# A change to a kernel

A Trainium2 kernel in raw Bass. Each change is traced through the code before it is run; then its result is given, and at the end why.

## The inputs

From the reference program:

~~~python
kernel_name = 'mk_macaron_d1_jaxref_r8_33ab12'
_drawn_inputs = setup_inputs
def setup_inputs(seed: int=0):
    np.random.seed(seed)
    _w = jnp.asarray
    def _L0_attn_setup():
        import jax, jax.numpy as jnp
        import numpy as np
        B, N, D = (4, 512, 128)
        EPS = 1e-05
        key = jax.random.key(seed)
        kx, kq, kk, kv, ka, kg, ko = jax.random.split(key, 7)
        s = D ** (-0.5)
        return {'x': jax.random.normal(kx, (B, N, D), dtype=jnp.float32), 'gamma': jnp.ones((D,), dtype=jnp.float32), 'wq': jax.random.normal(kq, (D, D), dtype=jnp.float32) * s, 'wk': jax.random.normal(kk, (D, D), dtype=jnp.float32) * s, 'wv': jax.random.normal(kv, (D, D), dtype=jnp.float32) * s, 'wa': jax.random.normal(ka, (D, 2 * D), dtype=jnp.float32) * s, 'wg': jax.random.normal(kg, (D, D), dtype=jnp.float32) * s, 'wo': jax.random.normal(ko, (D, D), dtype=jnp.float32) * s}
    _L0_attn_in = _L0_attn_setup()
    def _L0_ffn_setup():
        import jax, jax.numpy as jnp
        import numpy as np
        BLOCK = 16
        _GRID = jnp.array([0.0, 0.5, 1.0, 1.5, 2.0, 3.0, 4.0, 6.0], dtype=jnp.float32)
        _MID = jnp.array([0.25, 0.75, 1.25, 1.75, 2.5, 3.5, 5.0], dtype=jnp.float32)
        def fp4_quant_dequant(x):
            shape = x.shape
            xb = x.reshape(shape[:-1] + (shape[-1] // BLOCK, BLOCK))
            scale = jnp.max(jnp.abs(xb), axis=-1, keepdims=True) / 6.0
            scale = jnp.maximum(scale, jnp.float32(1e-12))
            xn = xb / scale
            idx = jnp.searchsorted(_MID, jnp.abs(xn))
            q = _GRID[idx] * jnp.sign(xn) * scale
            return q.reshape(shape)
        def fp4_linear(x, w):
            xq = fp4_quant_dequant(x)
            wq = fp4_quant_dequant(w)
            return jnp.einsum('bsk,nk->bsn', xq, wq)
        key = jax.random.key(seed)
        k1, k2, k3, k4 = jax.random.split(key, 4)
        H, I = (128, 352)
        x = jax.random.normal(k1, (4, 512, H), dtype=jnp.float32)
        w_gate = jax.random.normal(k2, (I, H), dtype=jnp.float32) * 0.02
        w_up = jax.random.normal(k3, (I, H), dtype=jnp.float32) * 0.02
        w_down = jax.random.normal(k4, (H, I), dtype=jnp.float32) * 0.02
        return {'x': x, 'w_gate': w_gate, 'w_up': w_up, 'w_down': w_down}
    _L0_ffn_in = _L0_ffn_setup()
    _d = {'L0_attn_x': _L0_attn_in['x'], 'L0_attn_gamma': _L0_attn_in['gamma'], 'L0_attn_wq': _L0_attn_in['wq'], 'L0_attn_wk': _L0_attn_in['wk'], 'L0_attn_wv': _L0_attn_in['wv'], 'L0_attn_wa': _L0_attn_in['wa'], 'L0_attn_wg': _L0_attn_in['wg'], 'L0_attn_wo': _L0_attn_in['wo'], 'L0_ffn_w_gate': _L0_ffn_in['w_gate'], 'L0_ffn_w_up': _L0_ffn_in['w_up'], 'L0_ffn_w_down': _L0_ffn_in['w_down']}
    _x0 = _d['L0_attn_x']
    _d['L0_attn_x'] = jax.random.normal(jax.random.fold_in(jax.random.key(seed), 1), (8, 256, 128), dtype=_x0.dtype)
    del _x0
    return _d
def setup_inputs(seed=0):
    import zlib
    import numpy as np
    out = dict(_drawn_inputs(seed))
    spreads = {'L0_attn_gamma': (1.0, 0.2)}
    factors = {'L0_ffn_w_gate': 4.936, 'L0_ffn_w_up': 4.626, 'L0_ffn_w_down': 4.722}
    for name, (base, spread) in spreads.items():
        noise = np.random.default_rng([zlib.crc32(name.encode()), seed]).standard_normal(out[name].shape)
        drawn = base * np.exp(spread * noise) if base else spread * noise
        out[name] = jnp.asarray(drawn.astype(out[name].dtype))
    for name, factor in factors.items():
        out[name] = (out[name] * factor).astype(out[name].dtype)
    return out
~~~

## The kernel

This version passes the check below. Parts that the changes do not touch are left out, as marked.

~~~python
from contextlib import ExitStack
import concourse.bass as bass
import numpy as np
from concourse import mybir
ALU = mybir.AluOpType
ACT = mybir.ActivationFunctionType
AX = mybir.AxisListType
F32 = mybir.dt.float32
BF16 = mybir.dt.bfloat16
I32 = mybir.dt.int32
P = 128
BANK = 512
BLOCK = 16
# ... lines 14 to 26 left out
def macaron(nc, x, gamma, wq, wk, wv, wa, wg, wo, w_gate, w_up, w_down, out):
    B, N, D = x.shape
    I = w_gate.shape[0]
    assert D == P and N == 2 * P
    TILES = B * N // P
    PAIRS = TILES // 2
    PD = 2 * D
    PI = 2 * I
    QC = PD + PI
    QB = QC // BLOCK
    CH = [(c, min(P, I - c)) for c in range(0, I, P)]
    NCH = len(CH)
# ... lines 39 to 43 left out
    CHUNK = BANK
    CHUNKS = B * N // CHUNK
# ... lines 46 to 52 left out
    with ExitStack() as ctx:
        def sb(name, shape, dt=F32):
            return ctx.enter_context(nc.sbuf_tensor(name, shape, dt))
        def sem(name):
            return ctx.enter_context(nc.semaphore(name))
        psum = ctx.enter_context(nc.psum_tensor("psum", [P, 8, BANK], F32))
        x_tok = sb("x_tok", [P, TILES, D])
        ident = sb("ident", [P, P])
# ... lines 61 to 65 left out
        w_amax = sb("w_amax", [P, W_COLS // BLOCK])
        w_nscale = sb("w_nscale", [P, W_COLS // BLOCK])
        w_inv = sb("w_inv", [P, W_COLS // BLOCK])
        w_sq = sb("w_sq", [P, W_COLS], BF16)
        w_round = sb("w_round", [P, W_COLS])
        gate_T = sb("gate_T", [P, I])
        up_T = sb("up_T", [P, I])
        down_T = sb("down_T", [P, NCH, D])
        gamma_col = sb("gamma_col", [P, 1])
        gamma_s = sb("gamma_s", [P, 1])
        proj_raw = sb("proj_raw", [P, 6, D])
        proj_w = sb("proj_w", [P, 6, D])
        wo_sb = sb("wo_sb", [P, D])
# ... lines 79 to 87 left out
        q_nscale = sb("q_nscale", [P, 3, QB])
        q_inv = sb("q_inv", [P, 2, QB])
        q_val = sb("q_val", [P, 2, QC])
        q_round = sb("q_round", [P, 2, QC])
        q_fp4 = sb("q_fp4", [P, 2, QC])
        pre_T = sb("pre_T", [P, AHEAD, PD])
        xh_T = sb("xh_T", [P, 2, 2, NCH + 1, P])
        silu = sb("silu", [P, 2, 2, I])
        L = B * N
        a_T = sb("a_T", [P, AHEAD, PD])
# ... lines 98 to 115 left out
        GATE, UP, TT, SQ, DN = 0, 1, 3, 5, 7
        up_ps = psum[:, UP:UP + 2, 0:I]
        down_ps = psum[:, DN, 0:PD].rearrange("p (t d) -> p t d", d=D)
        sq_ps = psum[:, SQ:SQ + 2, :].rearrange("p b n -> p (b n)").bitcast(I32)
        A_RI, A_QK, A_VG = (0, 5), (1, 6), (2, 3)
        A_XT = 4
        W_RI, W_QK, W_VG = (0, 1), (2, 3), (4, 5)
        LOW, HIGH = (4, 1, 0, 3), (5, 6, 2, 7)
        OUT = HIGH
# ... lines 125 to 157 left out
        q_scaled = sem("q_scaled")
        q_inverse = sem("q_inverse")
        q_valued = sem("q_valued")
        q_squared = sem("q_squared")
        q_added = sem("q_added")
        q_rounded = sem("q_rounded")
        q_fp4ed = sem("q_fp4ed")
        q_turned = sem("q_turned")
        q_T_ready = sem("q_T_ready")
        gate_done = sem("gate_done")
        up_done = sem("up_done")
# ... lines 169 to 174 stand in the diff
        last_rounded = sem("last_rounded")
        last_fp4ed = sem("last_fp4ed")
        last_turned = sem("last_turned")
        last_T_ready = sem("last_T_ready")
        last_down = sem("last_down")
        last_out = sem("last_out")
        ffn_added = sem("ffn_added")
        a_normed = sem("a_normed")
# ... lines 183 to 218 left out
        attn_added = sem("attn_added")
        def pair_of(f, j):
            return f * PAIRS + j
# ... lines 222 to 225 left out
        def round_of_x(f, j):
            if j >= AHEAD:
                return round_of(f, j - AHEAD)
            return batch(f, [first <= j < first + n for first, n in BATCHES[f]].index(True))
        def cols_of(s):
            return (0 if s + AHEAD < PAIRS else PD), QC
        def q_slot(f, s):
            return (len(BATCHES[f]) + s) % 2
# ... lines 234 to 239 stand in the diff
            return slice(PD + t * I, PD + (t + 1) * I)
        def batch_bank(f, b):
            return TT + (b % 2 if f == 0 else 1)
        def norm_count(f, j):
            return 2 * (j // 2 + 1) + f * 2 * (CHUNKS + PAIRS)
        def blocks(ap):
            return ap.rearrange("p (b k) -> p b k", k=BLOCK)
        def spread(ap, n):
            return ap.unsqueeze(2).to_broadcast([P, n, BLOCK])
        block = ctx.enter_context(nc.Block())
        @block.sync
        def _(sp):
            for n in range(LOADS):
                sp.dma_start(x_tok[:, n * TL:(n + 1) * TL, :], x_v[:, n * TL:(n + 1) * TL, :]).then_inc(x_in[n], 16)
                if n == 0:
                    sp.dma_start(w_raw[:, NCH * D:(2 * NCH - 1) * D].rearrange("p (c k) -> p c k", k=D),
                                 w_up[0:(NCH - 1) * P, :].rearrange("(c p) k -> p c k", p=P)).then_inc(w_in, 16)
                    sp.dma_start(w_raw[0:REST, (2 * NCH - 1) * D:2 * NCH * D], w_up[(NCH - 1) * P:I, :]).then_inc(w_in, 16)
# ... lines 258 to 260 left out
            for n, w in enumerate((wq, wk, wv, wg)):
# ... lines 262 to 264 left out
            for i in range(LAST):
                sp.wait_ge(ffn_added, pair_of(1, i) + 1)
                sp.dma_start(out_v[:, 2 * i:2 * i + 2, :], x_tok[:, 2 * i:2 * i + 2, :]).then_inc(out_done, 16)
            sp.wait_ge(last_out, 1)
            sp.dma_start(out_v[:, 2 * LAST, :], x_tok[:, 2 * LAST, :]).then_inc(out_done, 16)
            sp.wait_ge(out_done, 16 * (PAIRS + 1))
        @block.tensor
        def _(pe):
            def turn_batch(f, b):
                q, (first, n) = batch(f, b), BATCHES[f][b]
                pe.wait_ge(q_fp4ed, q + 1)
                wait(pe, q_T_ready, q)
                if f > 0:
                    pe.wait_ge(y_ready, 1)
                for k in range(2 * n):
                    mm = nc.tensor.transpose(psum[:, batch_bank(f, b), k * P:(k + 1) * P], q_fp4[:, b % 2, k * D:(k + 1) * D],
                                             ident[:, :])
                mm.then_inc(q_turned, 1)
            def turn(f, s):
                q, slot = round_of(f, s), q_slot(f, s)
                carried = s + AHEAD - PAIRS
                pe.wait_ge(q_fp4ed, q + 1)
                pe.wait_ge(q_T_ready, q)
                if f == 0 and carried >= 0:
                    pe.wait_ge(a_normed, 2 * carried + 2)
                    wait(pe, a_T_ready, carried)
                if f > 0 and s == 0:
                    pe.wait_ge(y_ready, 4)
                for t in range(2):
                    if f == 0 or carried < 0:
                        nc.tensor.transpose(psum[:, TT + t, NCH * P:(NCH + 1) * P], q_fp4[:, slot, t * D:(t + 1) * D], ident[:, :])
                    for c, (at, n) in enumerate(CH):
                        mm = nc.tensor.transpose(psum[0:n, TT + t, c * P:(c + 1) * P],
                                                 q_fp4[:, slot, PD + t * I + at:PD + t * I + at + n], ident[:, :])
                mm.then_inc(q_turned, 1)
            def x_T(j, t):
                if j < AHEAD:
                    return pre_T[:, j, t * P:(t + 1) * P]
                return xh_T[:, j % 2, t, NCH, :]
            def gate_mm(f, j, t):
                if t == 0:
                    pe.wait_ge(q_T_ready, round_of_x(f, j) + 1)
                    if f > 0 and j == 0:
                        pe.wait_ge(y_ready, 3)
                wait(pe, silu_ready, 2 * pair_of(f, j) + t)
                nc.tensor.matmul(psum[:, GATE, 0:I], x_T(j, t), gate_T[:, :], start=True, stop=True).then_inc(gate_done, 1)
            def up_mm(f, j):
                wait(pe, hid_ready, pair_of(f, j))
                if f > 0 and j == 0:
                    pe.wait_ge(y_ready, 2)
                    pe.wait_ge(attn_added, 3)
                for t in range(2):
                    mm = nc.tensor.matmul(psum[:, UP + t, 0:I], x_T(j, t), up_T[:, :], start=True, stop=True)
                mm.then_inc(up_done, 1)
            def down_mm(f, s):
                pe.wait_ge(q_T_ready, round_of(f, s) + 1)
                wait(pe, ffn_added, pair_of(f, s))
                if f > 0 and s == 0:
                    pe.wait_ge(attn_added, 4)
                for t in range(2):
                    for c, (at, n) in enumerate(CH):
                        mm = nc.tensor.matmul(psum[:, DN, t * D:(t + 1) * D], xh_T[0:n, s % 2, t, c, :], down_T[0:n, c, :],
                                              start=(c == 0), stop=(c == NCH - 1))
                mm.then_inc(down_ready, 1)
            def turn_down_weights():
                pe.wait_ge(w_fp4ed, 3)
                for c, (at, n) in enumerate(CH):
                    mm = nc.tensor.transpose(psum[0:n, DN, c * P:(c + 1) * P],
                                             w_raw[:, GU_COLS + at:GU_COLS + at + n], ident[:, :])
                mm.then_inc(w_turned, 1)
            def turn_a(i):
                pe.wait_ge(a_normed, 2 * i + 2)
                wait(pe, a_T_ready, i)
                for t in range(2):
                    at = (2 * i + t) * D
                    mm = nc.tensor.transpose(psum[:, A_XT, t * P:(t + 1) * P], a_norm[:, at:at + D], ident[:, :])
                mm.then_inc(a_turned, 1)
            def project_part(bank, i, weights):
                for half, w in enumerate(weights):
                    mm = nc.tensor.matmul(psum[:, bank[i % 2], half * N:(half + 1) * N], proj_w[:, w, :],
                                          a_T[:, i % AHEAD, :], start=True, stop=True)
                return mm
            def project_ri(i):
                pe.wait_ge(a_T_ready, i + 1)
                if i == 0:
                    pe.wait_ge(proj_ready, 1)
                    pe.wait_ge(silu_ready, 2 * PAIRS)
                if i == 1:
                    pe.wait_ge(q_rounded, FIRST_ROUND[1])
# ... lines 354 to 361 left out
            def project_vg(i):
                if i == 1:
                    pe.wait_ge(q_T_ready, FIRST_ROUND[1])
# ... lines 365 to 368 left out
            def project_x(c):
                pe.wait_ge(scanned, 2 * c + 2)
                nc.tensor.matmul(psum[:, OUT[c], :], ident[:, :],
                                 x_tok[:, c * CHUNK_TILES:(c + 1) * CHUNK_TILES, :].rearrange("p t d -> p (t d)"),
                                 start=True, stop=False, skip_group_check=True)
            def project_out(c):
                pe.wait_ge(y_ready, c + 1)
                for t in range(CHUNK_TILES):
                    at = c * CHUNK + t * P
                    mm = nc.tensor.matmul(psum[:, OUT[c], t * D:(t + 1) * D], y_out[:, at:at + P], wo_sb[:, :],
                                          start=False, stop=True, skip_group_check=True)
                mm.then_inc(attn_out, 1)
            def ffn_step(f, s):
                if s + 3 < PAIRS:
                    up_mm(f, s + 3)
                turn(f, s)
                if s + 3 < PAIRS:
                    gate_mm(f, s + 3, 1)
                down_mm(f, s)
                if s + 4 < PAIRS:
                    gate_mm(f, s + 4, 0)
            def turn_weights(m):
                for c, (at, n) in enumerate(CH):
                    mm = nc.tensor.transpose(psum[:, (GATE, UP)[m], at:at + n],
                                             w_raw[0:n, (m * NCH + c) * D:(m * NCH + c + 1) * D], ident[0:n, 0:n])
                mm.then_inc(w_turned, 1)
            pe.wait_ge(ident_ready, 1)
            pe.wait_ge(w_inverse, 1)
            for n in range(36):
                nc.tensor.transpose(psum[:, DN, 0:P], ident[:, :], ident[:, :])
# ... lines 399 to 409 left out
            up_mm(0, 0)
            gate_mm(0, 1, 0)
            gate_mm(0, 1, 1)
            up_mm(0, 1)
# ... lines 414 to 416 left out
            up_mm(0, 2)
# ... lines 418 to 420 left out
            for n in range(12):
                nc.tensor.transpose(psum[:, DN, 0:P], ident[:, :], ident[:, :])
# ... lines 423 to 427 left out
            turn(0, PAIRS - 2)
            project_ri(1)
            project_qk(1)
            turn(0, PAIRS - 1)
            project_ri(2)
            down_mm(0, PAIRS - 2)
# ... lines 434 to 437 left out
            down_mm(0, PAIRS - 1)
# ... lines 439 to 448 left out
            pe.wait_ge(gate_copied, PAIRS)
            pe.wait_ge(qk_copied, PAIRS)
            for c in range(CHUNKS - 1):
                project_x(c)
                project_out(c)
            turn_batch(1, 0)
            gate_mm(1, 0, 0)
            up_mm(1, 0)
# ... lines 457 to 470 stand in the diff
                pe.wait_ge(last_fp4ed, t + 1)
                pe.wait_ge(q_rounded, LAST_ROUND)
                for c, (at, n) in enumerate(CH):
# ... lines 474 to 485 stand in the diff
                    mm = nc.tensor.matmul(psum[:, LAST_DN[t], 0:D], xh_T[0:n, LAST % 2, t, c, :], down_T[0:n, c, :],
                                          start=(c == 0), stop=(c == NCH - 1))
                mm.then_inc(last_down, 1)
        @block.scalar
        def _(act):
            def square_weights(n, a, b):
                act.wait_ge(w_valued, n)
                nc.scalar.activation(w_sq[:, a:b], w_raw[:, a:b], ACT.Square, scale=SQUARE_SCALE).then_inc(w_squared, 1)
            def turned_weights(m):
                act.wait_ge(w_turned, m + 1)
                nc.scalar.copy((gate_T, up_T)[m][:, :], psum[:, (GATE, UP)[m], 0:I]).then_inc(w_ready, 1)
            def down_weights():
                act.wait_ge(w_turned, 3)
                nc.scalar.copy(down_T[:, 0:NCH - 1, :], psum[:, DN, 0:(NCH - 1) * P].rearrange("p (c n) -> p c n", n=D)
                               ).then_inc(w_ready, 1)
                nc.scalar.copy(down_T[0:REST, NCH - 1, :], psum[0:REST, DN, (NCH - 1) * P:NCH * P]).then_inc(w_ready, 1)
            def norm_x(f, j, slot, at):
                act.wait_ge(norm_ready, norm_count(f, j))
                for t in range(2):
                    tile = 2 * j + t
                    nc.scalar.activation(q_in[:, slot, at + t * D:at + (t + 1) * D], x_tok[:, tile, :], ACT.Identity,
                                         scale=norm_scale[:, tile:tile + 1], bias=norm_shift[:, tile:tile + 1]
                                         ).then_inc(x_normed, 1)
            def square_batch(f, b):
                q, n = batch(f, b), BATCHES[f][b][1] * PD
                act.wait_ge(q_valued, q + 1)
                wait(act, q_rounded, q - 1)
                if f > 0:
                    act.wait_ge(attn_added, b + 1)
                nc.scalar.activation(sq_ps[:, b % 2 * CHUNK:b % 2 * CHUNK + n], q_val[:, b % 2, 0:n], ACT.Square,
                                     scale=FOURTH_SCALE).then_inc(q_squared, 1)
            def square(f, s):
                q, (lo, hi) = round_of(f, s), cols_of(s)
                act.wait_ge(q_valued, q + 1)
                act.wait_ge(q_rounded, q)
                nc.scalar.activation(sq_ps[:, lo:hi], q_val[:, q_slot(f, s), lo:hi], ACT.Square,
                                     scale=FOURTH_SCALE).then_inc(q_squared, 1)
            def copy_batch(f, b):
                first, n = BATCHES[f][b]
                act.wait_ge(q_turned, batch(f, b) + 1)
                nc.scalar.copy(pre_T[:, first:first + n, :].rearrange("p j n -> p (j n)"), psum[:, batch_bank(f, b), 0:n * PD]
                               ).then_inc(q_T_ready, 1)
            def copy(f, s):
                act.wait_ge(q_turned, round_of(f, s) + 1)
                n = NCH + 1 if s + AHEAD < PAIRS else NCH
                nc.scalar.copy(xh_T[:, s % 2, :, 0:n, :].rearrange("p t c k -> p t (c k)"), psum[:, TT:TT + 2, 0:n * P]
                               ).then_inc(q_T_ready, 1)
            def silu_gate(f, j, t):
                act.wait_ge(gate_done, 2 * pair_of(f, j) + t + 1)
                wait(act, hid_ready, pair_of(f, j) - 1)
                nc.scalar.activation(silu[:, j % 2, t, :], psum[:, GATE, 0:I], ACT.Silu).then_inc(silu_ready, 1)
            def norm_a(i):
                act.wait_ge(norm_ready, 2 * (CHUNKS + i + 1))
                slot = q_slot(0, PAIRS - AHEAD + i)
                for t in range(2):
                    tile = 2 * i + t
                    out = q_fp4[:, slot, t * D:(t + 1) * D] if i < AHEAD else a_norm[:, tile * D:(tile + 1) * D]
                    nc.scalar.activation(out, x_tok[:, tile, :], ACT.Identity, scale=norm_scale[:, tile:tile + 1],
                                         bias=norm_shift[:, tile:tile + 1]).then_inc(a_normed, 1)
            def copy_a(i):
                if i < AHEAD:
                    act.wait_ge(q_turned, round_of(0, PAIRS - AHEAD + i) + 1)
                    turned = psum[:, TT:TT + 2, NCH * P:(NCH + 1) * P]
                else:
                    act.wait_ge(a_turned, i - AHEAD + 1)
                    wait(act, vg_done, i - AHEAD + 1)
                    turned = psum[:, A_XT, 0:PD].rearrange("p (t k) -> p t k", t=2)
                nc.scalar.copy(a_T[:, i % AHEAD, :].rearrange("p (t k) -> p t k", t=2), turned).then_inc(a_T_ready, 1)
# ... lines 554 to 559 left out
            def take_qk(i):
                act.wait_ge(qk_done, i + 1)
                nc.scalar.copy(qk[:, :, i * N:(i + 1) * N], psum[:, A_QK[i % 2], :].rearrange("p (h n) -> p h n", h=2)
                               ).then_inc(qk_copied, 1)
            def take_gate(i):
                act.wait_ge(vg_done, i + 1)
                nc.scalar.copy(gate[:, i * N:(i + 1) * N], psum[:, A_VG[i % 2], N:2 * N]).then_inc(gate_copied, 1)
            def magnitude(i):
                at = slice(i * N, (i + 1) * N)
# ... lines 569 to 571 left out
            def norm_later(f, s):
                if s + AHEAD < PAIRS:
                    norm_x(f, s + AHEAD, q_slot(f, s), 0)
            def ffn_step(f, s):
                copy(f, s)
                if f == 0 and s + AHEAD >= PAIRS:
                    copy_a(s + AHEAD - PAIRS)
                if s + 3 < PAIRS:
                    silu_gate(f, s + 3, 1)
                if s + 4 < PAIRS:
                    silu_gate(f, s + 4, 0)
                if f == 0 and 0 <= s + AHEAD + 1 - PAIRS < AHEAD:
                    norm_a(s + AHEAD + 1 - PAIRS)
                if s + 2 < PAIRS:
                    square(f, s + 2)
            act.dma_start(w_raw[:, 0:(NCH - 1) * D].rearrange("p (c k) -> p c k", k=D),
                          w_gate[0:(NCH - 1) * P, :].rearrange("(c p) k -> p c k", p=P)).then_inc(w_in, 16)
            act.dma_start(w_raw[0:REST, (NCH - 1) * D:NCH * D], w_gate[(NCH - 1) * P:I, :]).then_inc(w_in, 16)
# ... lines 590 to 618 left out
            silu_gate(0, 2, 1)
            norm_later(0, 2)
            silu_gate(0, 3, 0)
            square(0, 1)
# ... lines 623 to 629 left out
            copy(0, PAIRS - 2)
# ... lines 631 to 635 left out
            copy(0, PAIRS - 1)
# ... lines 637 to 664 left out
            def turn_fraction(c):
                at = slice(c * CHUNK, (c + 1) * CHUNK)
# ... lines 667 to 675 left out
                if c == 3:
                    act.wait_ge(kv_ready, PAIRS)
                    act.wait_ge(ffn_added, PAIRS)
# ... lines 679 to 684 left out
            def waves(c):
                at = slice(c * CHUNK, (c + 1) * CHUNK)
# ... lines 687 to 692 left out
            def silu_late(c):
                at = slice(c * CHUNK, (c + 1) * CHUNK)
# ... lines 695 to 713 left out
            def x_back(c):
                act.wait_ge(attn_out, c + 1)
                nc.scalar.copy(x_tok[:, c * CHUNK_TILES:(c + 1) * CHUNK_TILES, :].rearrange("p t d -> p (t d)"),
                               psum[:, OUT[c], :]).then_inc(attn_added, 1)
            x_back(0)
            norm_x(1, 0, 0, 0)
            norm_x(1, 1, 0, PD)
            x_back(1)
            square_batch(1, 0)
            norm_x(1, 2, 1, 0)
            norm_x(1, 3, 1, PD)
            x_back(2)
            copy_batch(1, 0)
            square_batch(1, 1)
# ... lines 728 to 741 stand in the diff
            norm_later(1, 3)
            for s in range(LAST - 2):
                ffn_step(1, s)
            copy(1, LAST - 2)
            act.wait_ge(hid_ready, 2 * PAIRS)
            for t in range(2):
# ... lines 748 to 754 stand in the diff
                nc.scalar.copy(xh_T[:, LAST % 2, t, 0:NCH, :].rearrange("p c k -> p (c k)"), psum[:, SQ + t, 0:NCH * P]
                               ).then_inc(last_T_ready, 1)
            act.wait_ge(last_out, 2)
            act.dma_start(out_v[:, 2 * LAST + 1, :], x_tok[:, 2 * LAST + 1, :]).then_inc(out_done, 16)
        @block.gpsimd
        def _(pool):
            def layer_norm_scale(f, c):
                n = CHUNK_TILES
                at = slice(c * n, (c + 1) * n)
                turned = f * CHUNKS + c + 1
# ... lines 765 to 767 left out
                nc.gpsimd.tensor_scalar(norm_shift[:, at], mean_var[:, at, 0], -1.0, None, ALU.mult).then_inc(mean_turned, 1)
# ... lines 769 to 772 left out
                nc.gpsimd.tensor_tensor(norm_shift[:, at], norm_shift[:, at], norm_scale[:, at], ALU.mult
                                        ).then_inc(norm_ready, 1)
            def value(q, slot, lo, hi):
                n = (hi - lo) // BLOCK
                pool.wait_ge(q_inverse, q + 1)
                nc.gpsimd.tensor_tensor(blocks(q_val[:, slot, lo:hi]), blocks(q_in[:, slot, lo:hi]),
                                        spread(q_inv[:, slot, lo // BLOCK:hi // BLOCK], n), ALU.mult).then_inc(q_valued, 1)
            def fp4(q, slot, lo, hi):
                n = (hi - lo) // BLOCK
                pool.wait_ge(q_rounded, q + 1)
                pool.wait_ge(q_scaled, 2 * q + 2)
                wait(pool, q_turned, q - 1)
                nc.gpsimd.tensor_tensor(blocks(q_fp4[:, slot, lo:hi]), blocks(q_round[:, slot, lo:hi]),
                                        spread(q_nscale[:, q % 3, lo // BLOCK:hi // BLOCK], n), ALU.mult).then_inc(q_fp4ed, 1)
            def w_value(n, a, b):
                pool.wait_ge(w_inverse, n)
                nc.gpsimd.tensor_tensor(blocks(w_raw[:, a:b]), blocks(w_raw[:, a:b]),
                                        spread(w_inv[:, a // BLOCK:b // BLOCK], (b - a) // BLOCK), ALU.mult
                                        ).then_inc(w_valued, 1)
            def down_fp4():
# ... lines 793 to 795 left out
                nc.gpsimd.tensor_tensor(blocks(w_raw[:, a:b]), blocks(w_round[:, a:b]),
                                        spread(w_nscale[:, a // BLOCK:b // BLOCK], (b - a) // BLOCK), ALU.mult
                                        ).then_inc(w_fp4ed, 1)
            def attn_norm_scale(i):
                at = slice(2 * i, 2 * i + 2)
                pool.wait_ge(pair_varied, 2 * i + 2)
                nc.gpsimd.tensor_scalar(pair_sq[:, i, :], pair_mean_var[:, i, :, 1], D + EPS, EPS * EPS,
                                        ALU.mult, ALU.add).then_inc(norm_squared, 1)
                nc.gpsimd.tensor_scalar(norm_shift[:, at], pair_mean_var[:, i, :, 0], -1.0, None, ALU.mult
                                        ).then_inc(mean_turned, 1)
                pool.wait_ge(norm_squared, CHUNKS + i + 1)
                nc.gpsimd.tensor_tensor(norm_scale[:, at], pair_sq[:, i, :], minus_half[:, 0:2], ALU.pow
                                        ).then_inc(norm_ready, 1)
                pool.wait_ge(mean_turned, CHUNKS + i + 1)
                pool.wait_ge(norm_ready, 2 * (CHUNKS + i) + 1)
                nc.gpsimd.tensor_tensor(norm_shift[:, at], norm_shift[:, at], norm_scale[:, at], ALU.mult
                                        ).then_inc(norm_ready, 1)
            def value_batch(f, b):
                value(batch(f, b), b % 2, 0, BATCHES[f][b][1] * PD)
            def fp4_batch(f, b):
                fp4(batch(f, b), b % 2, 0, BATCHES[f][b][1] * PD)
            def ffn_step(f, d):
                if d < PAIRS:
                    value(round_of(f, d), q_slot(f, d), *cols_of(d))
                if f == 0 and d in (5, 6):
                    attn_norm_scale(d - 4)
                if 1 <= d <= PAIRS:
                    fp4(round_of(f, d - 1), q_slot(f, d - 1), *cols_of(d - 1))
# ... lines 824 to 828 left out
            nc.gpsimd.memset(ident[:, :], 0.0).then_inc(ident_zero, 1)
# ... lines 830 to 833 left out
            nc.gpsimd.affine_select(out=ident[:, :], in_=ident[:, :], compare_op=ALU.not_equal, fill=1.0,
# ... lines 835 to 842 left out
            nc.gpsimd.tensor_scalar(gamma_s[:, :], gamma_col[:, :], float(np.float32(np.sqrt(D))), None, ALU.mult
# ... lines 844 to 855 left out
            def gated(c):
                at = slice(c * CHUNK, (c + 1) * CHUNK)
                pool.wait_ge(qk_copied, 2 * c + 2)
                pool.wait_ge(gate_ready, c + 1)
                nc.gpsimd.tensor_tensor(q_gate[:, at], q_gate[:, at], gate[:, at], ALU.mult).then_inc(q_gate_ready, 1)
# ... lines 861 to 864 left out
            def denominator(i):
                at = slice(i * N, (i + 1) * N)
                pool.wait_ge(radius_ready, i + 1)
                nc.gpsimd.tensor_tensor(denom[:, at], radii[:, 0, at], radius[:, at], ALU.add).then_inc(denom_ready, 1)
            def half_tangent(i):
                at = slice(i * N, (i + 1) * N)
                pool.wait_ge(inverse_ready, i + 1)
                pool.wait_ge(y_half_ready, i + 1)
                nc.gpsimd.tensor_tensor(tangent[:, at], y_half[:, at], denom[:, at], ALU.mult).then_inc(tangent_ready, 1)
            def half_turns(c, odd):
                at = slice(c * CHUNK, (c + 1) * CHUNK)
# ... lines 876 to 879 left out
                nc.gpsimd.tensor_scalar(by_two, below, float(sign * np.pi / 2), float(-sign * np.pi / 4), ALU.mult, ALU.add
# ... lines 881 to 906 left out
                half_turns(c, 0)
                half_turns(c, 1)
            def sine_kv(c):
                at = slice(c * CHUNK, (c + 1) * CHUNK)
                pool.wait_ge(sin_ready, c + 1)
                nc.gpsimd.tensor_tensor(y_half[:, at], kv[:, at], sine[:, at], ALU.mult).then_inc(kv_sined, 1)
            def sine_back(c):
                at = slice(c * CHUNK, (c + 1) * CHUNK)
                pool.wait_ge(scanned, 2 * c + 1)
# ... lines 916 to 923 stand in the diff
            sine_back(1)
            layer_norm_scale(1, 0)
            gated(2)
            sine_back(2)
            value_batch(1, 0)
            layer_norm_scale(1, 1)
            gated(3)
            fp4_batch(1, 0)
            value_batch(1, 1)
            layer_norm_scale(1, 2)
            sine_back(3)
# ... lines 935 to 937 left out
            value(round_of(1, 1), q_slot(1, 1), *cols_of(1))
            fp4(round_of(1, 0), q_slot(1, 0), *cols_of(0))
            for d in range(2, LAST):
                ffn_step(1, d)
            pool.wait_ge(q_inverse, LAST_ROUND + 1)
            n = I // BLOCK
            for t in range(2):
                at = last_cols(t)
# ... lines 946 to 959 stand in the diff
            nc.vector.memset(w_raw[REST:P, (NCH - 1) * D:NCH * D], 0.0).then_inc(w_pad, 1)
            nc.vector.memset(w_raw[REST:P, (2 * NCH - 1) * D:2 * NCH * D], 0.0).then_inc(w_pad, 1)
            def chunk_stats(f, c):
                done = f * CHUNKS + c
                wait(dve, varied, done * CHUNK_TILES)
                for t in range(CHUNK_TILES):
                    nc.vector.bn_stats(stats[:, t, :], x_tok[:, c * CHUNK_TILES + t, :]).then_inc(stated, 1)
                for t in range(CHUNK_TILES):
                    dve.wait_ge(stated, done * CHUNK_TILES + t + 1)
                    nc.vector.bn_aggr(mean_var[:, c * CHUNK_TILES + t, :], stats[:, t, :]).then_inc(varied, 1)
            def block_amax(amax, src):
                return nc.vector.tensor_reduce(amax, blocks(src), AX.X, ALU.max, apply_absolute_value=True)
# ... lines 972 to 975 left out
            def scales(q, slot, lo, hi):
                a, b = lo // BLOCK, hi // BLOCK
                if lo < PD:
# ... lines 979 to 981 left out
                nc.vector.tensor_scalar(q_inv[:, slot, a:b], q_amax[:, slot, a:b], 4 * SIXTH * TIE_DOWN,
                                        4 * SCALE_MIN * TIE_DOWN, ALU.mult, ALU.max).then_inc(q_scaled, 1)
                wait(dve, q_fp4ed, q - 2)
                nc.vector.tensor_scalar(q_nscale[:, q % 3, a:b], q_amax[:, slot, a:b], -4 * SIXTH, -4 * SCALE_MIN,
                                        ALU.mult, ALU.min).then_inc(q_scaled, 1)
                dve.wait_ge(q_scaled, 2 * q + 1)
                nc.vector.reciprocal(q_inv[:, slot, a:b], q_inv[:, slot, a:b]).then_inc(q_inverse, 1)
            scales.x_tiles = {}
            for f in range(2):
                for b, (first, n) in enumerate(BATCHES[f]):
                    scales.x_tiles[batch(f, b)] = 2 * pair_of(f, first + n)
                for s in range(PAIRS - AHEAD):
                    scales.x_tiles[round_of(f, s)] = 2 * pair_of(f, s + AHEAD + 1)
            def rounding(q, slot, lo, hi, sq):
                dve.wait_ge(q_squared, q + 1)
                wait(dve, q_fp4ed, q - 1)
                round_add(q_round[:, slot, lo:hi], sq, q_val[:, slot, lo:hi], MAGIC / 4).then_inc(q_added, 1)
                dve.wait_ge(q_added, q + 1)
                round_subtract(q_round[:, slot, lo:hi], sq, MAGIC / 4).then_inc(q_rounded, 1)
            def batch_scales(f, b):
                scales(batch(f, b), b % 2, 0, BATCHES[f][b][1] * PD)
            def batch_rounding(f, b):
                n = BATCHES[f][b][1] * PD
                rounding(batch(f, b), b % 2, 0, n, sq_ps[:, b % 2 * CHUNK:b % 2 * CHUNK + n])
            def hidden(f, j):
                dve.wait_ge(silu_ready, 2 * pair_of(f, j) + 2)
                dve.wait_ge(up_done, pair_of(f, j) + 1)
                nc.vector.tensor_tensor(q_in[:, q_slot(f, j), PD:QC].rearrange("p (t n) -> p t n", t=2), silu[:, j % 2, :, :], up_ps,
                                        ALU.mult).then_inc(hid_ready, 1)
            def leave(f, j):
                at = x_tok[:, 2 * j:2 * j + 2, :]
                dve.wait_ge(down_ready, pair_of(f, j) + 1)
                nc.vector.scalar_tensor_tensor(out=at, in0=down_ps, scalar=0.5, in1=at, op0=ALU.mult, op1=ALU.add
                                               ).then_inc(ffn_added, 1)
            def attn_stats(i):
                dve.wait_ge(ffn_added, i + 1)
# ... lines 1018 to 1022 left out
            def after_hidden(f, d):
                if d < PAIRS:
                    dve.wait_ge(hid_ready, pair_of(f, d) + 1)
                    scales(round_of(f, d), q_slot(f, d), *cols_of(d))
                if d >= 3:
                    leave(f, d - 3)
                if 1 <= d <= PAIRS:
                    lo, hi = cols_of(d - 1)
                    rounding(round_of(f, d - 1), q_slot(f, d - 1), lo, hi, sq_ps[:, lo:hi])
# ... lines 1032 to 1037 left out
            def weights(n, a, b):
                ba, bb = a // BLOCK, b // BLOCK
                w, amax, nscale, inv = w_raw[:, a:b], w_amax[:, ba:bb], w_nscale[:, ba:bb], w_inv[:, ba:bb]
                def w_amax_scale():
                    block_amax(amax, w).then_inc(w_amaxed, 1)
                    dve.wait_ge(w_amaxed, n)
                    nc.vector.tensor_scalar(nscale, amax, -SIXTH, -SCALE_MIN, ALU.mult, ALU.min).then_inc(w_scaled, 1)
                    nc.vector.tensor_scalar(inv, amax, SIXTH * TIE_DOWN, SCALE_MIN * TIE_DOWN, ALU.mult, ALU.max
# ... lines 1046 to 1055 left out
            def gate_up_fp4(m):
                a, b = m * NCH * D, (m + 1) * NCH * D
                dve.wait_ge(w_rounded, 1)
                nc.vector.tensor_tensor(blocks(w_raw[:, a:b]), blocks(w_round[:, a:b]),
                                        spread(w_nscale[:, a // BLOCK:b // BLOCK], (b - a) // BLOCK), ALU.mult
                                        ).then_inc(w_fp4ed, 1)
            def side_imag(i):
                at, slot = slice(i * N, (i + 1) * N), i % 2
# ... lines 1064 to 1067 left out
                nc.vector.tensor_tensor(y_half[:, at], side[:, at], psum[:, A_RI[slot], N:2 * N], ALU.mult
                                        ).then_inc(y_half_ready, 1)
            def keys_values(i):
                at, slot = slice(i * N, (i + 1) * N), i % 2
                dve.wait_ge(qk_copied, i + 1)
                dve.wait_ge(gate_copied, i + 1)
                nc.vector.tensor_tensor(kv[:, at], qk[:, 1, at], psum[:, A_VG[slot], 0:N], ALU.mult
                                        ).then_inc(kv_ready, 1)
            def inverse(i):
                at = slice(i * N, (i + 1) * N)
# ... lines 1078 to 1126 left out
            def angle(c):
                at = slice(c * CHUNK, (c + 1) * CHUNK)
# ... lines 1129 to 1135 left out
            def fraction(c):
                at = slice(c * CHUNK, (c + 1) * CHUNK)
                dve.wait_ge(whole_ready, c + 1)
                dve.wait_ge(angle_ready, c + 1)
                nc.vector.scalar_tensor_tensor(out=turns[:, at], in0=psum[:, LOW[c], :].bitcast(I32), scalar=float(-np.pi),
                                               in1=tangent[:, at], op0=ALU.mult, op1=ALU.add).then_inc(frac_ready, 1)
# ... lines 1142 to 1152 left out
            def cosine_kv(c):
                at = slice(c * CHUNK, (c + 1) * CHUNK)
                dve.wait_ge(cos_ready, c + 1)
                nc.vector.tensor_tensor(denom[:, at], kv[:, at], psum[:, LOW[c], :], ALU.mult).then_inc(kv_cosined, 1)
            def scans(c):
                at = slice(c * CHUNK, (c + 1) * CHUNK)
                dve.wait_ge(coef_cut, c + 1)
                dve.wait_ge(kv_sined, c + 1)
                nc.vector.tensor_tensor_scan(tangent[:, at], psum[:, HIGH[c], :], y_half[:, at], 0.0, ALU.mult, ALU.add
                                             ).then_inc(scanned, 1)
                dve.wait_ge(kv_cosined, c + 1)
                nc.vector.tensor_tensor_scan(recip[:, at], psum[:, HIGH[c], :], denom[:, at], 0.0, ALU.mult, ALU.add
                                             ).then_inc(scanned, 1)
            def recombine(c):
                at = slice(c * CHUNK, (c + 1) * CHUNK)
                low = psum[:, LOW[c], :]
# ... lines 1169 to 1174 stand in the diff
                nc.vector.tensor_tensor(low, low, y_half[:, at], ALU.add).then_inc(y_sum, 1)
                dve.wait_ge(y_sum, c + 1)
                nc.vector.tensor_tensor(y_out[:, at], low, q_gate[:, at], ALU.mult).then_inc(y_ready, 1)
            def add_attn(c):
                dve.wait_ge(attn_added, c + 1)
                chunk_stats(1, c)
            cosine_kv(0)
# ... lines 1182 to 1188 stand in the diff
            cosine_kv(2)
            scans(2)
            batch_scales(1, 0)
            add_attn(1)
            recombine(2)
            batch_rounding(1, 0)
            batch_scales(1, 1)
            add_attn(2)
            cosine_kv(3)
            scans(3)
            batch_rounding(1, 1)
            recombine(3)
            ffn_step(1, 0)
# ... lines 1202 to 1207 stand in the diff
                at = last_cols(t)
                dve.wait_ge(last_squared, t + 1)
# ... lines 1210 to 1215 stand in the diff
                dve.wait_ge(last_down, t + 1)
                nc.vector.scalar_tensor_tensor(out=at, in0=psum[:, LAST_DN[t], 0:D], scalar=0.5, in1=at, op0=ALU.mult, op1=ALU.add
                                               ).then_inc(last_out, 1)
_INS = ["L0_attn_x", "L0_attn_gamma", "L0_attn_wq", "L0_attn_wk", "L0_attn_wv", "L0_attn_wa", "L0_attn_wg", "L0_attn_wo",
        "L0_ffn_w_gate", "L0_ffn_w_up", "L0_ffn_w_down"]
_OUTS = [((8, 256, 128), "float32")]
def kernel(**inputs):
    import numpy as _np
# ... lines 1224 to 1232 left out
    for i, (shape, dtype) in enumerate(_OUTS):
# ... lines 1234 to 1238 left out
~~~

## The check

Each version is built for the chip and then run in the instruction-level simulator with its race detector on. The run must end, and the outputs must be finite and agree with the reference within bounds. A version can fail by a data race, a semaphore race, a deadlock, NaN or inf, wrong values, a read of memory that it has not written, or a refusal by the build. The simulator fills memory that was never written with NaN and refuses most reads of bytes that still belong to an earlier tile. The race detector takes semaphore waits and drains, with what follows from them, as order. Queue order serves between TensorE's matmuls and transposes, except in the row-tile case below; on another engine it does not order a compute instruction's write after an earlier compute instruction's read, whatever the distance. It also counts as data races, when nothing orders them, two engines on one PSUM bank and 32-partition quadrant, reads included; two matmuls from different row tiles of one tiling mode into one bank and quadrant; and two Pool instructions in which different Q7 cores both read or both write the same 16 partitions, the cores being counted from each operand's start partition. A wait on an engine's compute instruction covers its earlier compute instructions. Most reads of SBUF or PSUM bytes last written under another tensor's name are refused, padding included.

## Change 1, to the kernel above

~~~diff
--- before.py
+++ after.py
@@ -169,6 +169,8 @@
         silu_ready = sem("silu_ready")
         hid_ready = sem("hid_ready")
         down_ready = sem("down_ready")
+        sixth_turned = sem("sixth_turned")
+        sixth_T_ready = sem("sixth_T_ready")
         last_valued = sem("last_valued")
         last_squared = sem("last_squared")
         last_added = sem("last_added")
@@ -234,6 +236,7 @@
         LAST = PAIRS - 1
         LAST_ROUND = round_of(1, LAST)
         LAST_SLOT = q_slot(1, LAST)
+        SIXTH_SLOT = q_slot(1, LAST - 1)
         last_sq = [psum[:, UP + t, 0:I].bitcast(I32) for t in range(2)]
         LAST_DN = (GATE, TT)
         def last_cols(t):
@@ -457,14 +460,17 @@
             gate_mm(1, 0, 1)
             project_x(CHUNKS - 1)
             gate_mm(1, 1, 0)
+            project_out(CHUNKS - 1)
             gate_mm(1, 1, 1)
+            up_mm(1, 1)
             turn_batch(1, 1)
-            project_out(CHUNKS - 1)
             gate_mm(1, 2, 0)
-            up_mm(1, 1)
             gate_mm(1, 2, 1)
             gate_mm(1, 3, 0)
             up_mm(1, 2)
+            pe.wait_ge(attn_added, 4)
+            for n in range(14):
+                nc.tensor.transpose(psum[:, DN, 0:P], ident[:, :], ident[:, :])
             for s in range(LAST - 1):
                 ffn_step(1, s)
             def turn_last(t):
@@ -474,12 +480,35 @@
                     mm = nc.tensor.transpose(psum[0:n, SQ + t, c * P:(c + 1) * P],
                                              q_fp4[:, LAST_SLOT, PD + t * I + at:PD + t * I + at + n], ident[:, :])
                 mm.then_inc(last_turned, 1)
-            turn(1, LAST - 1)
+            def turn_sixth(t):
+                pe.wait_ge(q_fp4ed, LAST_ROUND)
+                pe.wait_ge(q_T_ready, LAST_ROUND - 1)
+                for c, (at, n) in enumerate(CH):
+                    mm = nc.tensor.transpose(psum[0:n, TT + t, c * P:(c + 1) * P],
+                                             q_fp4[:, SIXTH_SLOT, PD + t * I + at:PD + t * I + at + n], ident[:, :])
+                mm.then_inc(q_turned if t else sixth_turned, 1)
+            def down_sixth(t):
+                if t == 0:
+                    pe.wait_ge(sixth_T_ready, 1)
+                    pe.wait_ge(ffn_added, pair_of(1, LAST - 1))
+                else:
+                    pe.wait_ge(q_T_ready, LAST_ROUND)
+                for c, (at, n) in enumerate(CH):
+                    mm = nc.tensor.matmul(psum[:, DN, t * D:(t + 1) * D], xh_T[0:n, (LAST - 1) % 2, t, c, :], down_T[0:n, c, :],
+                                          start=(c == 0), stop=(c == NCH - 1))
+                if t == 1:
+                    mm.then_inc(down_ready, 1)
+            def idle(n):
+                for _ in range(n):
+                    nc.tensor.transpose(psum[:, GATE, 0:P], ident[:, :], ident[:, :])
+            pe.wait_ge(silu_ready, 4 * PAIRS)
+            idle(6)
+            turn_sixth(0)
+            turn_sixth(1)
+            down_sixth(0)
             turn_last(0)
-            down_mm(1, LAST - 1)
+            down_sixth(1)
             turn_last(1)
-            pe.wait_ge(silu_ready, 4 * PAIRS)
-            pe.wait_ge(q_T_ready, LAST_ROUND)
             for t in range(2):
                 pe.wait_ge(last_T_ready, t + 1)
                 for c, (at, n) in enumerate(CH):
@@ -728,14 +757,14 @@
             silu_gate(1, 0, 0)
             silu_gate(1, 0, 1)
             norm_later(1, 0)
+            silu_gate(1, 1, 0)
+            x_back(3)
+            silu_gate(1, 1, 1)
             norm_later(1, 1)
-            silu_gate(1, 1, 0)
-            silu_gate(1, 1, 1)
             copy_batch(1, 1)
-            x_back(3)
             silu_gate(1, 2, 0)
+            square(1, 0)
             silu_gate(1, 2, 1)
-            square(1, 0)
             silu_gate(1, 3, 0)
             norm_later(1, 2)
             square(1, 1)
@@ -748,7 +777,12 @@
                 act.wait_ge(last_valued, t + 1)
                 nc.scalar.activation(last_sq[t], q_val[:, LAST_SLOT, last_cols(t)], ACT.Square,
                                      scale=FOURTH_SCALE).then_inc(last_squared, 1)
-            copy(1, LAST - 1)
+            act.wait_ge(sixth_turned, 1)
+            nc.scalar.copy(xh_T[:, (LAST - 1) % 2, 0, 0:NCH, :].rearrange("p c k -> p (c k)"), psum[:, TT, 0:NCH * P]
+                           ).then_inc(sixth_T_ready, 1)
+            act.wait_ge(q_turned, LAST_ROUND)
+            nc.scalar.copy(xh_T[:, (LAST - 1) % 2, 1, 0:NCH, :].rearrange("p c k -> p (c k)"), psum[:, TT + 1, 0:NCH * P]
+                           ).then_inc(q_T_ready, 1)
             act.wait_ge(down_ready, 2 * PAIRS - 2)
             for t in range(2):
                 act.wait_ge(last_turned, t + 1)
@@ -916,8 +950,8 @@
                 nc.gpsimd.tensor_tensor(y_half[:, at], sine[:, at], tangent[:, at], ALU.mult).then_inc(sin_back, 1)
             sine_kv(0)
             sine_kv(1)
+            sine_back(0)
             gated(0)
-            sine_back(0)
             sine_kv(2)
             sine_kv(3)
             gated(1)
@@ -946,14 +980,12 @@
                 nc.gpsimd.tensor_tensor(blocks(q_val[:, LAST_SLOT, at]), blocks(q_in[:, LAST_SLOT, at]),
                                         spread(q_inv[:, LAST_SLOT, at.start // BLOCK:at.stop // BLOCK], n), ALU.mult
                                         ).then_inc(last_valued, 1)
-            fp4(LAST_ROUND - 1, q_slot(1, LAST - 1), *cols_of(LAST - 1))
             pool.wait_ge(q_turned, LAST_ROUND - 1)
-            for t in range(2):
-                at = last_cols(t)
-                pool.wait_ge(last_rounded, t + 1)
-                nc.gpsimd.tensor_tensor(blocks(q_fp4[:, LAST_SLOT, at]), blocks(q_round[:, LAST_SLOT, at]),
-                                        spread(q_nscale[:, LAST_ROUND % 3, at.start // BLOCK:at.stop // BLOCK], n), ALU.mult
-                                        ).then_inc(last_fp4ed, 1)
+            at = last_cols(0)
+            pool.wait_ge(last_rounded, 1)
+            nc.gpsimd.tensor_tensor(blocks(q_fp4[:, LAST_SLOT, at]), blocks(q_round[:, LAST_SLOT, at]),
+                                    spread(q_nscale[:, LAST_ROUND % 3, at.start // BLOCK:at.stop // BLOCK], n), ALU.mult
+                                    ).then_inc(last_fp4ed, 1)
         @block.vector
         def _(dve):
             nc.vector.memset(psum[REST:P, TT:TT + 2, (NCH - 1) * P:NCH * P], 0.0).then_inc(h_pad, 1)
@@ -1169,6 +1201,8 @@
                 dve.wait_ge(scanned, 2 * c + 2)
                 dve.wait_ge(kv_cosined, c + 1)
                 nc.vector.tensor_tensor(low, low, recip[:, at], ALU.mult).then_inc(cos_back, 1)
+                if c == 0:
+                    cosine_kv(1)
                 dve.wait_ge(cos_back, c + 1)
                 dve.wait_ge(sin_back, c + 1)
                 dve.wait_ge(q_gate_ready, c + 1)
@@ -1182,7 +1216,6 @@
             fraction(3)
             scans(0)
             recombine(0)
-            cosine_kv(1)
             scans(1)
             add_attn(0)
             recombine(1)
@@ -1202,6 +1235,13 @@
             add_attn(3)
             for d in range(1, PAIRS):
                 ffn_step(1, d)
+            at = slice(cols_of(LAST - 1)[0], cols_of(LAST - 1)[1])
+            dve.wait_ge(q_rounded, LAST_ROUND)
+            dve.wait_ge(q_scaled, 2 * LAST_ROUND)
+            dve.wait_ge(q_turned, LAST_ROUND - 2)
+            nc.vector.tensor_tensor(blocks(q_fp4[:, SIXTH_SLOT, at]), blocks(q_round[:, SIXTH_SLOT, at]),
+                                    spread(q_nscale[:, (LAST_ROUND - 1) % 3, at.start // BLOCK:at.stop // BLOCK],
+                                           2 * I // BLOCK), ALU.mult).then_inc(q_fp4ed, 1)
             leave(1, LAST - 2)
             dve.wait_ge(q_fp4ed, LAST_ROUND - 1)
             for t in range(2):
@@ -1210,6 +1250,12 @@
                 round_add(q_round[:, LAST_SLOT, at], last_sq[t], q_val[:, LAST_SLOT, at], MAGIC / 4).then_inc(last_added, 1)
                 dve.wait_ge(last_added, t + 1)
                 round_subtract(q_round[:, LAST_SLOT, at], last_sq[t], MAGIC / 4).then_inc(last_rounded, 1)
+            dve.wait_ge(last_rounded, 2)
+            dve.wait_ge(q_turned, LAST_ROUND - 1)
+            dve.wait_ge(last_fp4ed, 1)
+            nc.vector.tensor_tensor(blocks(q_fp4[:, LAST_SLOT, at]), blocks(q_round[:, LAST_SLOT, at]),
+                                    spread(q_nscale[:, LAST_ROUND % 3, at.start // BLOCK:at.stop // BLOCK], I // BLOCK),
+                                    ALU.mult).then_inc(last_fp4ed, 1)
             leave(1, LAST - 1)
             for t in range(2):
                 at = x_tok[:, 2 * LAST + t, :]
~~~

### Trace

1. The diff, hunk by hunk.
 - Semaphores `sixth_turned` and `sixth_T_ready`; index `SIXTH_SLOT`.
 - PE tail: `project_out(CHUNKS - 1)` and `up_mm(1, 1)` move earlier, and 14 idle transposes go to bank DN.
 - `turn(1, LAST - 1)` and its `down_mm` are split into `turn_sixth` (banks 3, 4) and `down_sixth` (bank 7), with idle transposes into GATE.
 - ACT: `x_back(3)` and `square(1, 0)` move earlier; the copy of the sixth pair is split in two.
 - Pool: `sine_back(0)` goes before `gated(0)`; the fp4 of round `LAST_ROUND - 1` and the second last fp4 leave Pool.
 - DVE: `cosine_kv(1)` moves into `recombine(0)`; those two fp4 instructions arrive, incrementing `q_fp4ed` and `last_fp4ed`.

2. Numbers. PAIRS = 8, LAST = 7, I = 352, NCH = 3, PD = 256, QC = 960, CHUNKS = 4. The definitions of AHEAD, BATCHES and round_of are left out. The sq slices of `b % 2 * CHUNK`, the norm calls for pairs 0 to 3 and `square_batch` fit two batches of two pairs and AHEAD = 4. Then round_of(1, s) = 12 + s and LAST_ROUND = 19; pair 5 is round 17, pair 6 is round 18. Slots: pair 6 uses 0, pair 7 uses 1. Only the differences matter below.

3. Can the reordered PE, ACT and DVE code of the seam deadlock? PE reaches `project_out(3)` after `gate_mm(1, 1, 0)`, which needs silu_ready 18, given by `silu_gate(1, 0, 1)`. ACT has `silu_gate(1, 1, 0)` before `x_back(3)`, so `gate_mm(1, 1, 1)` gets its 19. y_ready 4 comes from `recombine(3)`, behind `batch_rounding(1, 1)`, whose square ACT issues before any of this. `up_mm(1, 1)` needs hid_ready 9 from `ffn_step(1, 0)` on DVE, whose left-out lines hold the hidden call. The printed lines show no cycle.

4. Are the banks safe there? The 14 transposes into DN = 7 follow `pe.wait_ge(attn_added, 4)`, so the read of OUT[3] = 7 by `x_back(3)` is over. `turn_batch(1, 1)` writes bank 4, LOW[0], after y_ready 1. `up_mm(1, 1)` writes banks 1 and 2 after y_ready 4 and hid_ready 9. The six idle transposes into GATE follow silu_ready 32, the last ACT read of that bank. These orders hold.

5. `cosine_kv(1)` inside `recombine(0)`: it reads LOW[1] = bank 1 and writes the chunk-1 columns of denom. `scans(1)` still comes later and waits kv_cosined 2. On Pool, `sine_back(0)` waits scanned 1, from `scans(0)`, which needs kv_sined 1 from `sine_kv(0)`, still before it. No count changes meaning.

6. `last_fp4ed` now has two producers, Pool for t = 0 and DVE for t = 1. Can the two increments swap? DVE has `dve.wait_ge(last_fp4ed, 1)` before its own increment, so it goes from 1 to 2 always. On DVE, `at` is still last_cols(1) from the loop. Its q_fp4 slot 1 was last read by round 17's turn, and q_turned >= 18 covers that read. This one is ordered.

7. `q_fp4ed` also has two producers. Pool increments it for rounds 0 to 17 (values 1 to 18); DVE's `.then_inc(q_fp4ed, 1)` is meant to be 19. Is DVE's increment behind Pool's eighteenth? The waits in front of it are `dve.wait_ge(q_rounded, LAST_ROUND)` = 19, `q_scaled` 38 and `dve.wait_ge(q_turned, LAST_ROUND - 2)` = 17. The first two are DVE's own increments. q_turned 17 means the turn of round 16, which needed q_fp4ed 17 only. None of the three names round 17's fp4.

8. Does something earlier on DVE imply it? `rounding` of round 18 does `wait(dve, q_fp4ed, q - 1)` = 17. `scales` of round 19 does `wait(dve, q_fp4ed, q - 2)` = 17. `leave(1, 4)` waits down_ready 13, from `down_mm(1, 4)`, on round 16. `hidden(1, 7)` needs `up_mm(1, 7)` and `gate_mm(1, 7, 1)`, both in PE's `ffn_step(1, 4)`, ahead of `turn(1, 5)`. `leave(1, 5)`, whose down_ready 14 would cover round 17, stands after the new instruction.

9. And through ACT and Pool? `rounding` of round 18 waits q_squared 19, from ACT's `square(1, 6)` in `ffn_step(1, 4)`, which waits q_valued 19. Pool gives that in `ffn_step(1, 6)`, whose order is `value` of round 18 first, `fp4` of round 17 after it. A wait on an engine's compute instruction covers its earlier compute instructions, not the following one. So fp4 of round 17 may be pending on Pool when DVE has finished rounding round 18 and writes its fp4.

10. Followed to the failure. With Pool at 17, DVE's increment makes 18. PE's `turn(1, 5)` does `pe.wait_ge(q_fp4ed, q + 1)` = 18, meant for Pool's write of q_fp4 slot 1; DVE's increment for slot 0 can meet it instead. The following `dve.wait_ge(q_fp4ed, LAST_ROUND - 1)` = 18 can likewise be met by DVE's own increment plus 17 from Pool. In the removed form both rounds were Pool's fp4 calls, in order on one queue with one producer. Different increments can now meet one wait.

11. Consequence of the same gap: `turn(1, 5)` could read slot 1 before Pool's write. This is a data race that depends on the miscount; the semaphore itself is the first thing unordered.

12. Remaining places. The new DVE products read q_round and q_nscale in SBUF and write fp32 SBUF, all from partition 0, which are legal operands. `turn_sixth(0)` and `(1)` wait q_fp4ed 19, all increments. Their banks 3 and 4 wait q_T_ready 18, so the copy of round 17 is done. `down_sixth(1)` waits q_T_ready 19, so LAST_DN's bank 3 is free of ACT's sixth copies. `down_sixth(0)` waits ffn_added 14, so DN has been read. Its second group's start flag clears the bank's bits after the first group is complete, which loses nothing.

13. Weighing. The data paths of the tail and the seam look ordered, and no deadlock shows. The one fault is `q_fp4ed` raised by Pool and DVE with no order between 18 and 19, though waits for 18 exist on PE and DVE. It does not depend on a particular timing for a detector that takes waits and drains, with what follows from them, as order. The forecast is a semaphore race on `q_fp4ed`; a data race report on q_fp4 or q_round is the next most likely form.

Verdict before the run: it fails with a semaphore race (chance of passing: 8 in 100).

### Result

The version failed with a semaphore race.

~~~text
SemaphoreRace: DVE (I-2300) increments semaphore 142:q_fp4ed from 19 to 20 and is not ordered after PE (I-702)'s wait for it >= 19, which can be met by Pool (I-1578) (incremented it to 19) and also by this update: on hardware the wait may pass after either.
~~~

## Trying a fix

Step 7 found it, one count low: PE's wait for 19 is `turn(1, 5)`, Pool's 19 is pair 5's fp4, DVE's 20 is pair 6's. The repair can order DVE's increment after Pool's; `last_fp4ed`, the other shared semaphore, already has such a wait.

~~~diff
--- before.py
+++ after.py
@@ -1240,4 +1240,5 @@
             dve.wait_ge(q_scaled, 2 * LAST_ROUND)
             dve.wait_ge(q_turned, LAST_ROUND - 2)
+            dve.wait_ge(q_fp4ed, LAST_ROUND - 1)
             nc.vector.tensor_tensor(blocks(q_fp4[:, SIXTH_SLOT, at]), blocks(q_round[:, SIXTH_SLOT, at]),
                                     spread(q_nscale[:, (LAST_ROUND - 1) % 3, at.start // BLOCK:at.stop // BLOCK],
~~~

With LAST_ROUND = 20 the new wait asks for 19, all of Pool's increments, so DVE's twentieth follows every one that PE's wait counted. It cannot close a cycle: Pool's pair 5 fp4 needs rounding and turns that precede this point. The wait also covers Pool's reads of q_round. The main risk is a race elsewhere in the reordered seam that this message hid. Chance of passing: 88 in 100.

The patched version passed the check.

The run confirms that the added wait cures the race; it bears on the seam only as far as the simulator checks, and the patched version was not run on a chip. DVE's product for pair 6 can no longer overlap Pool's `fp4` of pair 5, and the later `dve.wait_ge(q_fp4ed, LAST_ROUND - 1)` is now redundant. "the other shared semaphore" is false: DVE and Pool both raise `w_fp4ed` as well.

## Why change 1 failed

The rule behind the message: an increment that a wait did not count, but by which it can also be met, must be ordered after that wait, or after the increments that it counted. Before the change Pool alone raised `q_fp4ed`, round by round.

A chip can be harmed, timing permitting (not run): the Trainium skill's page "Trainium Architecture — The Big Picture" says engines synchronise only through semaphores, and PE would transpose slot 1 of `q_fp4` before Pool wrote it.

The trace in hindsight. Steps 7 to 10 decided it, by the true cause.

Step 2 is false: "round_of(1, s) = 12 + s" and "LAST_ROUND = 19", inferred from left-out lines. The message's 19 to 20 gives 20, so pairs 5 and 6 are rounds 18 and 19. The round numbers and round-based counts in steps 6 to 13 are one low, that of `q_scaled` two low: "meant to be 19" is 20, "`q_scaled` 38" is 40, "`q_turned` ... = 17" is 18, and the turn's wait "= 18" is 19. The differences, and so the finding, hold.

Step 11's early read of slot 1 is closed in the patched version by the wait for `q_fp4ed` 19 before DVE's product. Its pass also settles the doubts over the seam and banks for the simulator.

To carry over. When one instruction of a counted series moves to another engine but keeps incrementing the same semaphore, check that its increment is ordered after the previous engine's increments that each earlier consumer's wait counts, or after that wait itself; a wait one round too old gives neither order, and either increment can then meet the consumer's wait.
